# A change to a kernel

A Trainium2 kernel in Tile for eight cores. Each change is traced through the code before it is run; then its result is given, and at the end why.

## The inputs

From the reference program:

~~~python
kernel_name = 'mk_adaln_d1_jaxref_r4_e1bc7a'
_drawn_inputs = setup_float32
def setup_float32(seed: int=0):
    np.random.seed(seed)
    _w = jnp.asarray
    def _L0_attn_setup():
        import jax, jax.numpy as jnp
        import numpy as np
        B, S, HID = (4, 256, 256)
        H, D = (16, 64)
        NEG_INF = -10000000000.0
        def rope_alternate(inputs, position, min_timescale=1.0, max_timescale=10000.0):
            d = inputs.shape[-1]
            half = d // 2
            fraction = 2.0 * jnp.arange(half, dtype=jnp.float32) / d
            timescale = min_timescale * (max_timescale / min_timescale) ** fraction
            sinusoid = position[:, :, None, None] / timescale
            sin, cos = (jnp.sin(sinusoid), jnp.cos(sinusoid))
            first, second = jnp.split(inputs, 2, axis=-1)
            return jnp.concatenate([(first * cos - second * sin).astype(inputs.dtype), (second * cos + first * sin).astype(inputs.dtype)], axis=-1)
        key = jax.random.key(0)
        k1, k2, k3 = jax.random.split(key, 3)
        x = jax.random.normal(k1, (B, S, HID), dtype=jnp.float32)
        wqkv = jax.random.normal(k2, (HID, 3 * H * D), dtype=jnp.float32) * (1.0 / np.sqrt(HID))
        wo = jax.random.normal(k3, (H * D, HID), dtype=jnp.float32) * (1.0 / np.sqrt(H * D))
        return {'x': x, 'wqkv': wqkv, 'wo': wo}
    _L0_attn_in = _L0_attn_setup()
    def _L0_ffn_setup():
        import jax, jax.numpy as jnp
        import numpy as np
        NUM_EXPERTS = 8
        HIDDEN = 256
        FFN = 1024
        BATCH = 2
        SEQ = 512
        key = jax.random.key(0)
        k_x, k_g, k_u, k_d = jax.random.split(key, 4)
        scale_in = 1.0 / np.sqrt(HIDDEN)
        scale_mid = 1.0 / np.sqrt(FFN)
        return {'hidden_states': jax.random.normal(k_x, (BATCH, SEQ, HIDDEN), dtype=jnp.float32), 'Wg': jax.random.normal(k_g, (NUM_EXPERTS, HIDDEN, FFN), dtype=jnp.float32) * scale_in, 'Wu': jax.random.normal(k_u, (NUM_EXPERTS, HIDDEN, FFN), dtype=jnp.float32) * scale_in, 'Wd': jax.random.normal(k_d, (NUM_EXPERTS, FFN, HIDDEN), dtype=jnp.float32) * scale_mid}
    _L0_ffn_in = _L0_ffn_setup()
    _L0_c = _w((lambda *s: np.random.randn(*s).astype(np.float32) * 0.05)(8, 256))
    _L0_wmod = _w((lambda *s: np.random.randn(*s).astype(np.float32) * 0.05)(256, 6 * 256) * 256 ** (-0.5))
    _d = {'L0_attn_x': _L0_attn_in['x'], 'L0_attn_wqkv': _L0_attn_in['wqkv'], 'L0_attn_wo': _L0_attn_in['wo'], 'L0_ffn_Wg': _L0_ffn_in['Wg'], 'L0_ffn_Wu': _L0_ffn_in['Wu'], 'L0_ffn_Wd': _L0_ffn_in['Wd'], 'L0_c': _L0_c, 'L0_wmod': _L0_wmod}
    _x0 = _d['L0_attn_x']
    _d['L0_attn_x'] = jax.random.normal(jax.random.fold_in(jax.random.key(0), 1), (8, 512, 256), dtype=_x0.dtype)
    del _x0
    return _d
def setup_float32(seed=0):
    import zlib
    import numpy as np
    out = dict(_drawn_inputs(seed))
    spreads = {}
    factors = {}
    for name, (base, spread) in spreads.items():
        noise = np.random.default_rng([zlib.crc32(name.encode()), seed]).standard_normal(out[name].shape)
        drawn = base * np.exp(spread * noise) if base else spread * noise
        out[name] = jnp.asarray(drawn.astype(out[name].dtype))
    for name, factor in factors.items():
        out[name] = (out[name] * factor).astype(out[name].dtype)
    return out
def setup_inputs():
    return {k: jnp.asarray(v).astype(jnp.bfloat16) for k, v in setup_float32(0).items()}
~~~

## The kernel

This version passes the check below.

~~~python
import contextlib
import numpy as np
import ml_dtypes
import concourse.bass as bass
import concourse.tile as tile
from concourse import mybir
BF16 = mybir.dt.bfloat16
F32 = mybir.dt.float32
ALU = mybir.AluOpType
ACTF = mybir.ActivationFunctionType
P = 128
S = 512
NB = 4
HID = 256
KC = 2
H = 16
D = 64
FQ = H * D
E = 8
FFN = 1024
FT = FFN // P
EPS = 1e-5
def input_shard_spec():
    b = ("core_a", "core_b", "hbm")
    return {"L0_attn_x": (b, None, None), "L0_c": (b, None)}
def _rope_tables():
    half = D // 2
    fraction = 2.0 * np.arange(half, dtype=np.float64) / D
    timescale = 10000.0**fraction
    ang = np.arange(S, dtype=np.float64)[None, :] / timescale[:, None]
    cos, sin = np.cos(ang), np.sin(ang)
    ct = np.concatenate([cos] * 4, axis=0)
    st = np.concatenate([sin] * 4, axis=0)
    t = np.stack([ct, st, -st], axis=1).reshape(P, 3, 2, S // 2)
    return np.ascontiguousarray(t.transpose(0, 2, 1, 3)).reshape(P, 3 * S).astype(ml_dtypes.bfloat16)
class DstSplit:
    def __init__(self, halves):
        self.halves = halves
    def __getitem__(self, key):
        p, k, cols = key
        n = S // 2
        a = cols.start // n
        return self.halves[a][p, k, cols.start - a * n : cols.stop - a * n]
def kernel(tc, ins, outs):
    nc = tc.nc
    x_d, wqkv_d, wo_d = ins["L0_attn_x"], ins["L0_attn_wqkv"], ins["L0_attn_wo"]
    wg_d, wu_d, wd_d = ins["L0_ffn_Wg"], ins["L0_ffn_Wu"], ins["L0_ffn_Wd"]
    c_d, wmod_d = ins["L0_c"], ins["L0_wmod"]
    out = outs[0]
    rope_d = nc.inline_tensor(_rope_tables(), name="rope_tables")
    with contextlib.ExitStack() as stack:
        stack.enter_context(tc.manual_schedule())
        cp = stack.enter_context(tc.sbuf_pool(name="const", bufs=1))
        ps = stack.enter_context(tc.psum_pool(name="ps", bufs=1))
        def bank(tag, shape, dtype, bufs=1):
            return ps.tile(shape, dtype, name=tag, tag=tag, bufs=bufs)
        x_sb = cp.tile([P, NB, HID], BF16, name="x_sb")
        c_sb = cp.tile([P, KC], BF16, name="c_sb")
        wmod_sb = cp.tile([P, KC, 6 * HID], BF16, name="wmod_sb", tag="W6")
        wqkv_sb = cp.tile([P, KC, 3 * FQ], BF16, name="wqkv_sb", tag="W12")
        rope_sb = cp.tile([P, 2, 3, S // 2], BF16, name="rope_sb")
        wo_sb = cp.tile([P, FT, HID], BF16, name="wo_sb")
        def load_x(eng, hb):
            eng.dma_start(out=x_sb[:, 2 * hb : 2 * hb + 2], in_=x_d[0, hb * 256 : (hb + 1) * 256].rearrange("(i p) d -> p i d", p=P))
        def load_wmod(eng, lo, hi):
            eng.dma_start(out=wmod_sb[:, :, lo:hi], in_=wmod_d[:, lo:hi].rearrange("(k p) f -> p k f", p=P))
        def load_wqkv(eng, lo, hi):
            eng.dma_start(out=wqkv_sb[:, :, lo:hi], in_=wqkv_d[:, lo:hi].rearrange("(k p) f -> p k f", p=P))
        def load_rope(a):
            nc.sync.dma_start(out=rope_sb[:, a], in_=rope_d[:, a * 3 * S // 2 : (a + 1) * 3 * S // 2].rearrange("p (t s) -> p t s", t=3))
        load_x(nc.sync, 0)
        nc.scalar.dma_start(out=c_sb[:], in_=c_d[0].rearrange("(k p) -> p k", p=P))
        load_wmod(nc.sync, 0, 512)
        load_wqkv(nc.sync, FQ, FQ + S)
        load_wqkv(nc.sync, 0, S)
        load_rope(0)
        load_wqkv(nc.sync, FQ + S, 2 * FQ)
        load_wqkv(nc.sync, S, FQ)
        load_x(nc.sync, 1)
        load_wqkv(nc.sync, 2 * FQ, 3 * FQ)
        load_wmod(nc.sync, 512, 1536)
        load_rope(1)
        nc.sync.dma_start(out=wo_sb[:], in_=wo_d.rearrange("(k p) f -> p k f", p=P))
        wg_sb = [cp.tile([P, KC, FFN], BF16, name=f"wg{e}") for e in range(E)]
        wu_sb = [cp.tile([P, KC, FFN], BF16, name=f"wu{e}") for e in range(E)]
        wd_sb = [cp.tile([P, FT, HID], BF16, name=f"wd{e}") for e in range(E)]
        def load_expert(e, what):
            dst, src = ((wg_sb, wg_d), (wu_sb, wu_d), (wd_sb, wd_d))[what]
            nc.sync.dma_start(out=dst[e][:], in_=src[e].rearrange("(k p) f -> p k f", p=P))
        for what in range(3):
            load_expert(0, what)
        wsrc = cp.tile([P, S], BF16, name="wsrc", tag="M1")
        keep = lambda n=1: warm_up(n, None)
        nc.vector.memset(wsrc[:], 0.0)
        ident = cp.tile([P, P], BF16, name="ident")
        nc.gpsimd.memset(ident[:], 0.0)
        nc.gpsimd.affine_select(out=ident[:], in_=ident[:], compare_op=ALU.not_equal, fill=1.0, base=0, pattern=[[-1, P]], channel_multiplier=1)
        mask = cp.tile([P, S], BF16, name="mask")
        nc.gpsimd.memset(mask[:], 0.0)
        nc.gpsimd.affine_select(out=mask[:, S - P : S], in_=mask[:, S - P : S], compare_op=ALU.is_ge, fill=-8e10, base=0, pattern=[[-1, P]], channel_multiplier=1)
        mhalf = cp.tile([P, NB], F32, name="mhalf")
        nc.gpsimd.memset(mhalf[:], -0.5)
        wk = stack.enter_context(tc.sbuf_pool(name="work", bufs=2))
        st = cp.tile([P, NB, 6], F32, name="st")
        mv = cp.tile([P, 2, NB, 2], F32, name="mv")
        rs = cp.tile([P, 2, NB], F32, name="rs")
        def layer_norm_T(src, blocks, dstT, which):
            layer_norm_stats(src, blocks, which)
            layer_norm_apply(src, blocks, dstT, which)
        def layer_norm_stats(src, blocks, which):
            b0, b1 = blocks[0], blocks[-1] + 1
            for b in blocks:
                sb = wk.tile([P, 6], F32, name="bst", tag="bst")
                nc.vector.bn_stats(sb[:], src[:, b, :])
                nc.vector.bn_aggr(mv[:, which, b, :], sb[:])
            nc.vector.tensor_scalar(rs[:, which, b0:b1], in0=mv[:, which, b0:b1, 1], scalar1=EPS, scalar2=None, op0=ALU.add)
            nc.gpsimd.tensor_tensor(rs[:, which, b0:b1], in0=rs[:, which, b0:b1], in1=mhalf[:, b0:b1], op=ALU.pow)
        def layer_norm_x(src, b, which, tag="mx"):
            xn = wk.tile([P, HID], BF16, name="xn")
            nc.vector.tensor_scalar(xn[:], in0=src[:, b, :], scalar1=mv[:, which, b, 0:1], scalar2=rs[:, which, b : b + 1], op0=ALU.subtract, op1=ALU.mult)
            tp = bank(tag, [P, KC, P], BF16, 2 if tag in "gu" else 1)
            for k in range(KC):
                nc.tensor.transpose(tp[:, k, :], xn[:, k * P : (k + 1) * P], ident[:])
            return tp
        def layer_norm_affine(tp, b, dstT, which, on_dve=False):
            for k in range(KC):
                if on_dve:
                    nc.vector.tensor_scalar(dstT[:, k, b * P : (b + 1) * P], in0=tp[:, k, :], scalar1=modT[which][:, 2 + k : 3 + k], scalar2=modT[which][:, k : k + 1], op0=ALU.mult, op1=ALU.add)
                    continue
                nc.scalar.activation(dstT[:, k, b * P : (b + 1) * P], tp[:, k, :], ACTF.Identity, scale=modT[which][:, 2 + k : 3 + k], bias=modT[which][:, k : k + 1])
        def layer_norm_apply(src, blocks, dstT, which, tag="mx"):
            for b in blocks:
                layer_norm_affine(layer_norm_x(src, b, which, tag), b, dstT, which)
        HS = S // 2
        qT = [cp.tile([P, H // 4, 2, HS], BF16, name=f"qT{a}") for a in range(2)]
        kT = [cp.tile([P, H // 4, 2, HS], BF16, name=f"kT{a}") for a in range(2)]
        v_sb = [cp.tile([P, H, D + 1], BF16, name=f"v{b}", tag=f"v{b}") for b in range(NB)]
        for b in range(NB):
            nc.gpsimd.memset(v_sb[b][:, :, D : D + 1], 1.0)
        hT = [cp.tile([P, KC, HS], BF16, name=f"hT{a}") for a in range(2)]
        h2T = [cp.tile([P, KC, HS], BF16, name=f"h2T{a}") for a in range(2)]
        x1 = [cp.tile([P, HID], F32, name=f"x1{b}") for b in range(NB)]
        def qk_unit(a, which, tg, dve_add=False, tag="g"):
            dst, base = ((kT[a], FQ), (qT[a], 0))[which]
            A = bank(tag, [P, 2, HS], F32, 2)
            for s_ in range(2):
                c0 = base + (2 * tg + s_) * P
                for k in range(KC):
                    nc.tensor.matmul(A[:, s_, :], lhsT=wperm[:, k, c0 : c0 + P], rhs=hT[a][:, k, :], start=(k == 0), stop=(k == KC - 1))
            a_sb = wk.tile([P, 2, HS], BF16, name="a_sb", tag="hh", bufs=4)
            nc.scalar.copy(a_sb[:], A[:])
            def rope():
                t1 = wk.tile([P, 2, HS], BF16, name="t1", tag="s")
                t2 = wk.tile([P, 2, HS], BF16, name="t2", tag="u_sb")
                nc.vector.tensor_tensor(t1[:], in0=a_sb[:], in1=rope_sb[:, a, 0, :].unsqueeze(1).to_broadcast([P, 2, HS]), op=ALU.mult)
                nc.vector.tensor_tensor(t2[:], in0=a_sb[:], in1=rope_sb[:, a, 1:3, :], op=ALU.mult)
                (nc.vector if dve_add else nc.gpsimd).tensor_tensor(dst[:, tg, :, :], in0=t1[:], in1=t2[:, ::-1, :], op=ALU.add)
            return rope
        def v_unit(b, hh):
            a = b // 2
            vp = bank("g", [P, S], F32, 2)
            for k in range(KC):
                nc.tensor.matmul(vp[:], lhsT=hT[a][:, k, (b % 2) * P : (b % 2 + 1) * P], rhs=wqkv_sb[:, k, 2 * FQ + hh * S : 2 * FQ + (hh + 1) * S], start=(k == 0), stop=(k == KC - 1))
            eng = nc.scalar.copy if b < 2 or (b + hh) % 2 else nc.vector.tensor_copy
            eng(v_sb[b][:, hh * 8 : (hh + 1) * 8, :D], vp[:].rearrange("p (h d) -> p h d", d=D))
        GH = 4
        class Attn:
            def __init__(self, i, wide):
                self.i, self.W = i, (i + 1) * P
                self.wide = wide
                self.nmax = wk.tile([P, H], F32, name="nmax")
                self.rc = wk.tile([P, H], F32, name="rc")
                self.cx = wk.tile([P, H, D], BF16, name="cx", bufs=1)
                self.lgs, self.mls, self.pTs, self.cps = {}, {}, {}, {}
            def mx(self, shape, dtype):
                return bank("acc" if self.wide and shape[1] == GH else "mx", shape, dtype)
            def lg(self, p):
                i, W = self.i, self.W
                if i == 0 and p in (1, 3):
                    banks = [bank(t, [P, S], F32) for t in ("mx", "acc")]
                elif self.wide and p % 2:
                    banks = [bank("u", [P, S], F32, 2) for _ in range(2)]
                else:
                    banks = [bank(f"lg{o}", [P, S], F32) for o in range(2)]
                tg, j0 = p // 2, (p % 2) * 2
                for half in range((i + 2) // 2):
                    c0, c1 = half * HS, min(W, (half + 1) * HS)
                    for s_ in range(2):
                        for o in range(2):
                            r0 = (j0 + o) * 32
                            nc.tensor.matmul(banks[o][:, c0:c1], lhsT=qT[i // 2][r0 : r0 + 32, tg, s_, (i % 2) * P : (i % 2 + 1) * P], rhs=kT[half][r0 : r0 + 32, tg, s_, : c1 - c0], start=(s_ == 0), stop=(s_ == 1), tile_position=(r0, 0))
                self.lgs[p] = banks
            def ttr(self, p):
                W = self.W
                if self.wide:
                    pair = wk.tile([P, 2, HS], F32, name="mlp", tag="ml")
                    tiles = [pair[:, o, :] for o in range(2)]
                else:
                    tiles = [wk.tile([P, S], F32, name="ml", tag="ml") for o in range(2)]
                for o, lg in enumerate(self.lgs.pop(p)):
                    h = 2 * p + o
                    nc.vector.tensor_tensor_reduce(out=tiles[o][:, :W], in0=lg[:, :W], in1=mask[:, S - W : S], scale=-0.125, scalar=3.0e38, op0=ALU.add, op1=ALU.min, accum_out=self.nmax[:, h : h + 1])
                    self.mls[h] = tiles[o]
            def ex(self, p):
                i, W = self.i, self.W
                if p % 2 == 0:
                    self.pr = wk.tile([P, GH, W], BF16, name="pr", tag="pr")
                for o in range(2):
                    h = 2 * p + o
                    nc.scalar.activation(self.pr[:, h % GH, :], self.mls.pop(h)[:, :W], ACTF.Exp, scale=-1.0, bias=self.nmax[:, h : h + 1])
                if p % 2:
                    pT = wk.tile([P, GH * (i + 1), P], BF16, name="pT", tag="t" if self.wide and p % 4 == 1 else "pT")
                    nc.sync.dma_start_transpose(pT[:], self.pr[:].rearrange("p g w -> p (g w)"))
                    next_load(self, p)
                    self.pTs[p // 2] = pT
            def pv(self, g, tag=None):
                i, pT = self.i, self.pTs.pop(g)
                cps = bank(tag, [P, GH, D + 1], F32) if tag else self.mx([P, GH, D + 1], F32)
                for j in range(GH):
                    h = g * GH + j
                    for kb in range(i + 1):
                        nc.tensor.matmul(cps[:, j, :], lhsT=pT[:, j * (i + 1) + kb, :], rhs=v_sb[kb][:, h, :], start=(kb == 0), stop=(kb == i))
                self.cps[g] = cps
            def cxn(self, g):
                cps = self.cps.pop(g)
                sl = slice(g * GH, (g + 1) * GH)
                nc.vector.reciprocal(self.rc[:, sl], cps[:, :, D])
                nc.vector.tensor_tensor(self.cx[:, sl, :], in0=cps[:, :, :D], in1=self.rc[:, sl].unsqueeze(2).to_broadcast([P, GH, D]), op=ALU.mult)
            def ctp(self, g):
                cxf = self.cx[:].rearrange("p h d -> p (h d)")
                ctp = self.mx([P, 2, P], BF16)
                if g == 0:
                    self.cxT = wk.tile([P, FT, P], BF16, name="cxT", bufs=1)
                for k in range(2):
                    nc.tensor.transpose(ctp[:, k, :], cxf[:, (2 * g + k) * P : (2 * g + k + 1) * P], ident[:])
                nc.scalar.copy(self.cxT[:, 2 * g : 2 * g + 2], ctp[:])
            def wo(self):
                i = self.i
                wop = bank("u", [P, HID], F32, 2) if self.wide else bank("mx", [P, HID], F32)
                for k in range(FT):
                    nc.tensor.matmul(wop[:], lhsT=self.cxT[:, k, :], rhs=wo_sb[:, k, :], start=(k == 0), stop=(k == FT - 1))
                self.wop = wop
            def res(self):
                i, wop = self.i, self.wop
                nc.vector.tensor_tensor(x1[i][:], in0=wop[:], in1=x_sb[:, i, :], op=ALU.add)
                layer_norm_stats(X1(), [i], 1)
        class X1:
            def __getitem__(self, key):
                return x1[key[1]][:, :]
        LAG = 2
        class Ffn:
            def __init__(self, a, acc):
                self.a, self.acc = a, acc
                self.pairs = [(e, f) for e in range(E) for f in range(0, FT, 2)]
                self.hh = {}
            def up(self, n):
                e, f = self.pairs[n]
                g = bank("g", [P, 2, HS], F32, 2)
                u = bank("u", [P, 2, HS], F32, 2)
                for dstp, w in ((g, wg_sb[e]), (u, wu_sb[e])):
                    for j in range(2):
                        for k in range(KC):
                            nc.tensor.matmul(dstp[:, j, :], lhsT=w[:, k, (f + j) * P : (f + j + 1) * P], rhs=h2T[self.a][:, k, :], start=(k == 0), stop=(k == KC - 1))
                self.g, self.u = g, u
                self.t = wk.tile([P, 2, HS], F32, name="t")
                nc.scalar.activation(self.t[:], g[:], ACTF.Tanh, scale=0.5)
            def gate(self, n, pool_h):
                s = wk.tile([P, 2, HS], BF16, name="s")
                hh = wk.tile([P, 2, HS], BF16, name="hh", bufs=4)
                if pool_h:
                    u_sb = wk.tile([P, 2, HS], BF16, name="u_sb")
                    nc.scalar.copy(u_sb[:], self.u[:])
                nc.vector.scalar_tensor_tensor(s[:], in0=self.t[:], scalar=1.0, in1=self.g[:], op0=ALU.add, op1=ALU.mult)
                if pool_h:
                    nc.gpsimd.tensor_tensor(hh[:], in0=s[:], in1=u_sb[:], op=ALU.mult)
                else:
                    nc.vector.tensor_tensor(hh[:], in0=s[:], in1=self.u[:], op=ALU.mult)
                self.hh[n] = hh
            def down(self, n):
                if n < 0:
                    return
                e, f = self.pairs[n]
                hh = self.hh.pop(n)
                for j in range(2):
                    for b in range(2):
                        nc.tensor.matmul(self.acc[:, b, :], lhsT=hh[:, j, b * P : (b + 1) * P], rhs=wd_sb[e][:, f + j, :], start=(n == 0 and j == 0 and b == 0), stop=(n == len(self.pairs) - 1 and j == 1), skip_group_check=True)
        def finish(a, acc):
            mine = cp.tile([P, 2, HID], BF16, name=f"mine{a}", tag=f"M{a}")
            for b in range(2):
                tmp = wk.tile([P, HID], F32, name="tmp2", tag="tmp", bufs=1)
                nc.vector.tensor_tensor(tmp[:], in0=acc[:, b, :], in1=gates[:, 1, :], op=ALU.mult)
                nc.vector.tensor_tensor(mine[:, b, :], in0=tmp[:], in1=x1[2 * a + b][:], op=ALU.add)
            every = cp.tile([P, 8, 2 * HID], BF16, name=f"every{a}", tag=("W12", "W8")[a])
            with tc.collective(replica_groups=[list(range(8))], shared_outs=[every[:]], sems=1) as cc:
                (recv,) = cc.sems
                inc = cc.remote_dma_broadcast_einops(every[:], mine[:].rearrange("p b d -> p (b d)"), remote_sem=recv, repeat="R p f -> S p R f")
                cc.wait_inc(recv, inc, acquire=[every[:]])
            for r in range(8):
                nc.sync.dma_start(out=out[r, a * HS : (a + 1) * HS].rearrange("(i p) d -> p i d", p=P), in_=every[:, r, :].rearrange("p (i d) -> p i d", i=2))
        warm = bank("acc", [P, S], F32)
        def warm_up(n, warm=warm):
            warm = warm or bank("g", [P, S], F32, 2)
            for _ in range(n):
                nc.tensor.matmul(warm[:], lhsT=wsrc[:, :P], rhs=wsrc[:], start=True, stop=True)
        warm_up(8)
        layer_norm_stats(x_sb, [0, 1], 0)
        sc = cp.tile([P, KC], BF16, name="sc")
        scb = cp.tile([P, 2, KC, P], BF16, name="scb", tag="M0")
        modT = [cp.tile([P, 4], F32, name=f"modT{j}") for j in range(2)]
        gates = cp.tile([P, 2, HID], F32, name="gates")
        if True:
            th = wk.tile([P, KC], F32, name="th", bufs=1)
            nc.scalar.activation(th[:], c_sb[:], ACTF.Tanh, scale=0.5)
            tw = wk.tile([P, KC], F32, name="tw", bufs=1)
            nc.vector.scalar_tensor_tensor(tw[:], in0=th[:], scalar=1.0, in1=c_sb[:], op0=ALU.add, op1=ALU.mult)
            nc.vector.tensor_scalar(sc[:], in0=tw[:], scalar1=0.5, scalar2=None, op0=ALU.mult)
            lo = wk.tile([P, KC], F32, name="lo", bufs=1)
            nc.vector.scalar_tensor_tensor(lo[:], in0=tw[:], scalar=0.5, in1=sc[:], op0=ALU.mult, op1=ALU.subtract)
            nc.vector.tensor_copy(scb[:, 0], sc[:].unsqueeze(2).to_broadcast([P, KC, P]))
            nc.vector.tensor_copy(scb[:, 1], lo[:].unsqueeze(2).to_broadcast([P, KC, P]))
        def mod_columns(j0, vecs):
            mp = bank("mx", [P, 4], F32)
            for j, vec in enumerate(vecs):
                for hh in range(KC):
                    for k in range(KC):
                        nc.tensor.matmul(mp[:, 2 * j + hh : 2 * j + hh + 1], lhsT=wmod_sb[:, k, vec * HID + hh * P : vec * HID + hh * P + P], rhs=sc[:, k : k + 1], start=(k == 0), stop=(k == KC - 1))
            m = modT[j0 // 4]
            nc.vector.tensor_copy(m[:, 0:2], mp[:, 0:2])
            nc.vector.tensor_scalar(m[:, 2:4], in0=mp[:, 2:4], scalar1=1.0, scalar2=None, op0=ALU.add)
        mod_columns(0, (0, 1))
        warm_up(3)
        tps = [layer_norm_x(x_sb, b, 0, f"lg{b}") for b in range(2)]
        warm_up(4)
        wperm = cp.tile([P, KC, 2 * FQ], BF16, name="wperm", tag="W8")
        def build_wperm(base, hf, eng):
            c0 = base + hf * S
            for k in range(KC):
                src = wqkv_sb[:, k, c0 : c0 + S].rearrange("p (g j s c) -> p s g j c", g=2, j=4, s=2)
                dst = wperm[:, k, c0 : c0 + S].rearrange("p (g s j c) -> p s g j c", g=2, s=2, j=4)
                for s_ in range(2):
                    eng.tensor_copy(dst[:, s_], src[:, s_])
        def gate_mm(j):
            vec = (2, 5)[j]
            gp = bank("g", [P, HID], F32, 2)
            for q in range(2):
                for k in range(KC):
                    nc.tensor.matmul(gp[:], lhsT=scb[:, q, k, :], rhs=wmod_sb[:, k, vec * HID : (vec + 1) * HID], start=(q == 0 and k == 0), stop=(q == 1 and k == KC - 1))
            nc.scalar.copy(gates[:, j, :], gp[:])
        def gate_fix(j):
            g_ = gates[:, j, :]
            sg = wk.tile([P, HID], F32, name="sg", tag="tmp", bufs=1)
            nc.gpsimd.tensor_scalar(sg[:], in0=g_, scalar1=0.0, scalar2=2.0, op0=ALU.is_ge, op1=ALU.mult)
            nc.gpsimd.tensor_scalar(sg[:], in0=sg[:], scalar1=-1.0, scalar2=None, op0=ALU.add)
            nc.gpsimd.tensor_tensor(g_, in0=sg[:], in1=g_, op=ALU.mult)
            nc.gpsimd.tensor_scalar(g_, in0=g_, scalar1=0.25, scalar2=(1.0 if j == 0 else 0.5), op0=ALU.max, op1=ALU.mult)
            nc.gpsimd.tensor_tensor(g_, in0=sg[:], in1=g_, op=ALU.mult)
        def fold_gate():
            for k in range(0, FT, 2):
                w = wo_sb[:, k : k + 2, :]
                nc.gpsimd.tensor_tensor(w, in0=w, in1=gates[:, 0, :].unsqueeze(1).to_broadcast([P, 2, HID]), op=ALU.mult)
        loads = [(e, w) for e in range(1, E) for w in range(3)]
        def next_load(at, p):
            n = (1, 1, 2, 2)[at.i]
            if at.i == 1 and p > 3:
                n = 0
            for _ in range(n):
                if loads:
                    load_expert(*loads.pop(0))
        build_wperm(FQ, 0, nc.vector)
        build_wperm(0, 0, nc.gpsimd)
        build_wperm(FQ, 1, nc.gpsimd)
        build_wperm(0, 1, nc.gpsimd)
        for b in range(2):
            layer_norm_affine(tps[b], b, DstSplit(hT), 0, b == 1)
        K, Q = 0, 1
        pend = []
        def unit(a, which, tg, dve_add=False, tag="g"):
            pend.append(qk_unit(a, which, tg, dve_add, tag))
        def flush(n=1):
            for _ in range(n):
                if pend:
                    pend.pop(0)()
        at0, at1 = Attn(0, True), Attn(1, True)
        ats = [(at0, p) for p in range(8)] + [(at1, p) for p in range(8)]
        def lg_idx(n):
            if n < 16:
                ats[n][0].lg(ats[n][1])
        unit(0, K, 0, True)
        unit(0, Q, 0, True, "u")
        flush()
        unit(0, K, 1)
        flush()
        unit(0, Q, 1, False, "u")
        lg_idx(0)
        flush()
        unit(0, K, 2, True)
        lg_idx(1)
        flush()
        unit(0, Q, 2, False, "u")
        at0.ttr(0)
        at0.ex(0)
        flush()
        unit(0, K, 3)
        at0.ttr(1)
        at0.ex(1)
        flush()
        lg_idx(2)
        unit(0, Q, 3, False, "u")
        lg_idx(3)
        at0.ttr(2)
        at0.ex(2)
        flush()
        v_unit(0, 0)
        at0.ttr(3)
        at0.ex(3)
        flush()
        lg_idx(4)
        v_unit(0, 1)
        lg_idx(5)
        seq = {}
        def at_idx(n, *fns):
            seq.setdefault(n, []).extend(fns)
        layer_norm_stats(x_sb, [2, 3], 0)
        at_idx(4, lambda: at0.pv(0), lambda: v_unit(1, 0))
        at_idx(5, lambda: at0.cxn(0), lambda: mod_columns(4, (3, 4)), lambda: gate_mm(0), lambda: gate_fix(0))
        at_idx(6, lambda: at0.pv(1), lambda: v_unit(1, 1), fold_gate)
        at_idx(7, lambda: at0.cxn(1), lambda: at0.ctp(0), keep)
        at_idx(8, lambda: at0.pv(2), lambda: layer_norm_apply(x_sb, [2], DstSplit(hT), 0, "g"), keep)
        at_idx(9, lambda: at0.cxn(2), lambda: at0.ctp(1), keep)
        at_idx(10, lambda: at0.pv(3), lambda: layer_norm_apply(x_sb, [3], DstSplit(hT), 0, "g"), keep)
        at_idx(11, lambda: at0.cxn(3), lambda: at0.ctp(2), keep)
        at_idx(12, keep, lambda: unit(1, K, 0))
        at_idx(13, lambda: at1.pv(0), lambda: at0.ctp(3), keep)
        at_idx(14, lambda: unit(1, Q, 0), lambda: at1.cxn(0))
        at_idx(15, lambda: at0.wo(), flush)
        for n in range(4, 16):
            at, p = ats[n]
            at.ttr(p)
            lg_idx(n + 2)
            at.ex(p)
            for fn in seq.get(n, []):
                fn()
        at1.pv(1, "lg0")
        at0.res()
        at1.ctp(0)
        at1.cxn(1)
        unit(1, K, 1)
        flush()
        at1.pv(2, "lg1")
        layer_norm_apply(X1(), [0], DstSplit(h2T), 1, "g")
        unit(1, Q, 1, False, "u")
        at1.cxn(2)
        at1.ctp(1)
        at1.pv(3, "acc")
        flush()
        at1.cxn(3)
        v_unit(2, 0)
        at1.ctp(2)
        at1.ctp(3)
        at1.wo()
        at1.res()
        v_unit(2, 1)
        flush()
        unit(1, K, 2)
        v_unit(3, 0)
        layer_norm_apply(X1(), [1], DstSplit(h2T), 1)
        flush()
        v_unit(3, 1)
        acc = bank("acc", [P, 2, HID], F32)
        fa = Ffn(0, acc)
        at2 = Attn(2, False)
        at3 = Attn(3, False)
        NP = len(fa.pairs)
        front, back = {}, {}
        def at_slot(d, n, fn):
            d.setdefault(n, []).append(fn)
        steps = []
        for at in (at2, at3):
            for p in range(8):
                steps.append((at, p))
        for m, (at, p) in enumerate(steps):
            n = int(m * 26 / 16)
            at_slot(back, n, lambda at=at, p=p: (at.lg(p), at.ttr(p)))
            at_slot(front, n + 1, lambda at=at, p=p: at.ex(p))
            if p % 2:
                at_slot(back, n + 4, lambda at=at, p=p: (at.pv(p // 2), at.cxn(p // 2)))
                at_slot(back, n + 5, lambda at=at, p=p: at.ctp(p // 2))
            if p == 7:
                at_slot(back, n + 6, lambda at=at: (at.wo(), at.res()))
        at_slot(back, 25, lambda: layer_norm_apply(X1(), [2], DstSplit(h2T), 1))
        at_slot(back, 1, lambda: (unit(1, Q, 2), flush()))
        at_slot(back, 3, lambda: (unit(1, K, 3), flush()))
        at_slot(back, 5, lambda: (unit(1, Q, 3), flush()))
        for n in range(NP):
            fa.up(n)
            for fn in front.pop(n, []):
                fn()
            fa.gate(n, n % 4 != 3)
            fa.down(n - LAG)
            for fn in back.pop(n, []):
                fn()
        for n in range(NP - LAG, NP):
            fa.down(n)
        for d in (front, back):
            for n in sorted(d):
                for fn in d[n]:
                    fn()
        layer_norm_apply(X1(), [3], DstSplit(h2T), 1)
        acc_a, acc = acc, bank("lg0", [P, 2, HID], F32)
        fb = Ffn(1, acc)
        gate_mm(1)
        gate_fix(1)
        for n in range(NP):
            fb.up(n)
            fb.gate(n, False)
            fb.down(n - LAG)
            if n == 6:
                finish(0, acc_a)
        for n in range(NP - LAG, NP):
            fb.down(n)
        finish(1, acc)
~~~

## The check

Each version is built for the chip and then run in the instruction-level simulator with its race detector on. The run must end, and the outputs must be finite and agree with the reference within bounds. A version can fail by a data race, a semaphore race, a deadlock, NaN or inf, wrong values, a read of memory that it has not written, or a refusal by the build. The simulator fills memory that was never written with NaN and refuses most reads of bytes that still belong to an earlier tile. Tile gives a tile its slot at its first write; tiles of one tag take their slots in the order in which the code first writes them, while other ready work may be reordered; a deadlock over slots is found when the kernel is built.

## Change 1, to the kernel above

~~~diff
--- before.py
+++ after.py
@@ -34,13 +34,13 @@
     t = np.stack([ct, st, -st], axis=1).reshape(P, 3, 2, S // 2)
     return np.ascontiguousarray(t.transpose(0, 2, 1, 3)).reshape(P, 3 * S).astype(ml_dtypes.bfloat16)
 class DstSplit:
-    def __init__(self, halves):
-        self.halves = halves
+    def __init__(self, parts):
+        self.parts = parts
     def __getitem__(self, key):
         p, k, cols = key
-        n = S // 2
+        n = S // len(self.parts)
         a = cols.start // n
-        return self.halves[a][p, k, cols.start - a * n : cols.stop - a * n]
+        return self.parts[a][p, k, cols.start - a * n : cols.stop - a * n]
 def kernel(tc, ins, outs):
     nc = tc.nc
     x_d, wqkv_d, wo_d = ins["L0_attn_x"], ins["L0_attn_wqkv"], ins["L0_attn_wo"]
@@ -138,7 +138,7 @@
         for b in range(NB):
             nc.gpsimd.memset(v_sb[b][:, :, D : D + 1], 1.0)
         hT = [cp.tile([P, KC, HS], BF16, name=f"hT{a}") for a in range(2)]
-        h2T = [cp.tile([P, KC, HS], BF16, name=f"h2T{a}") for a in range(2)]
+        h2T = [cp.tile([P, KC, P], BF16, name=f"h2T{b}") for b in range(NB)]
         x1 = [cp.tile([P, HID], F32, name=f"x1{b}") for b in range(NB)]
         def qk_unit(a, which, tg, dve_add=False, tag="g"):
             dst, base = ((kT[a], FQ), (qT[a], 0))[which]
@@ -165,9 +165,9 @@
             eng(v_sb[b][:, hh * 8 : (hh + 1) * 8, :D], vp[:].rearrange("p (h d) -> p h d", d=D))
         GH = 4
         class Attn:
-            def __init__(self, i, wide):
+            def __init__(self, i, wide, late=99):
                 self.i, self.W = i, (i + 1) * P
-                self.wide = wide
+                self.wide, self.late = wide, late
                 self.nmax = wk.tile([P, H], F32, name="nmax")
                 self.rc = wk.tile([P, H], F32, name="rc")
                 self.cx = wk.tile([P, H, D], BF16, name="cx", bufs=1)
@@ -178,7 +178,7 @@
                 i, W = self.i, self.W
                 if i == 0 and p in (1, 3):
                     banks = [bank(t, [P, S], F32) for t in ("mx", "acc")]
-                elif self.wide and p % 2:
+                elif self.wide and p % 2 and p < self.late:
                     banks = [bank("u", [P, S], F32, 2) for _ in range(2)]
                 else:
                     banks = [bank(f"lg{o}", [P, S], F32) for o in range(2)]
@@ -249,26 +249,26 @@
                 return x1[key[1]][:, :]
         LAG = 2
         class Ffn:
-            def __init__(self, a, acc):
-                self.a, self.acc = a, acc
-                self.pairs = [(e, f) for e in range(E) for f in range(0, FT, 2)]
-                self.hh = {}
+            def __init__(self, units):
+                self.units = units
+                self.hh, self.acc = {}, {}
+                self.seen = {}
             def up(self, n):
-                e, f = self.pairs[n]
-                g = bank("g", [P, 2, HS], F32, 2)
-                u = bank("u", [P, 2, HS], F32, 2)
+                blk, e, f = self.units[n]
+                g = bank("g", [P, 4, P], F32, 2)
+                u = bank("u", [P, 4, P], F32, 2)
                 for dstp, w in ((g, wg_sb[e]), (u, wu_sb[e])):
-                    for j in range(2):
+                    for j in range(4):
                         for k in range(KC):
-                            nc.tensor.matmul(dstp[:, j, :], lhsT=w[:, k, (f + j) * P : (f + j + 1) * P], rhs=h2T[self.a][:, k, :], start=(k == 0), stop=(k == KC - 1))
+                            nc.tensor.matmul(dstp[:, j, :], lhsT=w[:, k, (f + j) * P : (f + j + 1) * P], rhs=h2T[blk][:, k, :], start=(k == 0), stop=(k == KC - 1))
                 self.g, self.u = g, u
-                self.t = wk.tile([P, 2, HS], F32, name="t")
+                self.t = wk.tile([P, 4, P], F32, name="t")
                 nc.scalar.activation(self.t[:], g[:], ACTF.Tanh, scale=0.5)
             def gate(self, n, pool_h):
-                s = wk.tile([P, 2, HS], BF16, name="s")
-                hh = wk.tile([P, 2, HS], BF16, name="hh", bufs=4)
+                s = wk.tile([P, 4, P], BF16, name="s")
+                hh = wk.tile([P, 4, P], BF16, name="hh", bufs=4)
                 if pool_h:
-                    u_sb = wk.tile([P, 2, HS], BF16, name="u_sb")
+                    u_sb = wk.tile([P, 4, P], BF16, name="u_sb")
                     nc.scalar.copy(u_sb[:], self.u[:])
                 nc.vector.scalar_tensor_tensor(s[:], in0=self.t[:], scalar=1.0, in1=self.g[:], op0=ALU.add, op1=ALU.mult)
                 if pool_h:
@@ -279,24 +279,36 @@
             def down(self, n):
                 if n < 0:
                     return
-                e, f = self.pairs[n]
+                blk, e, f = self.units[n]
                 hh = self.hh.pop(n)
-                for j in range(2):
-                    for b in range(2):
-                        nc.tensor.matmul(self.acc[:, b, :], lhsT=hh[:, j, b * P : (b + 1) * P], rhs=wd_sb[e][:, f + j, :], start=(n == 0 and j == 0 and b == 0), stop=(n == len(self.pairs) - 1 and j == 1), skip_group_check=True)
-        def finish(a, acc):
-            mine = cp.tile([P, 2, HID], BF16, name=f"mine{a}", tag=f"M{a}")
-            for b in range(2):
+                a = blk // 2
+                first = a not in self.acc
+                if first:
+                    self.acc[a] = bank(("acc", "lg0")[a], [P, 2, HID], F32)
+                self.seen[blk] = self.seen.get(blk, 0) + 1
+                for j in range(4):
+                    nc.tensor.matmul(self.acc[a][:, blk % 2, :], lhsT=hh[:, j, :], rhs=wd_sb[e][:, f + j, :], start=(first and j == 0), stop=(self.seen[blk] == 2 * E and j == 3), skip_group_check=True)
+        mines = {}
+        def finish_blocks(acc, blocks, tag, last=False):
+            nb = len(blocks)
+            a = blocks[0] // 2
+            if a not in mines:
+                mines[a] = cp.tile([P, 2, HID], BF16, name=f"mine{a}", tag=f"M{a}")
+            c0 = blocks[0] % 2
+            mine = mines[a][:, c0 : c0 + nb, :]
+            for b in blocks:
                 tmp = wk.tile([P, HID], F32, name="tmp2", tag="tmp", bufs=1)
-                nc.vector.tensor_tensor(tmp[:], in0=acc[:, b, :], in1=gates[:, 1, :], op=ALU.mult)
-                nc.vector.tensor_tensor(mine[:, b, :], in0=tmp[:], in1=x1[2 * a + b][:], op=ALU.add)
-            every = cp.tile([P, 8, 2 * HID], BF16, name=f"every{a}", tag=("W12", "W8")[a])
+                nc.vector.tensor_tensor(tmp[:], in0=acc[:, b % 2, :], in1=gates[:, 1, :], op=ALU.mult)
+                nc.vector.tensor_tensor(mines[a][:, b % 2, :], in0=tmp[:], in1=x1[b][:], op=ALU.add)
+            every = cp.tile([P, 8, nb * HID], BF16, name=f"every{blocks[0]}", tag=tag)
             with tc.collective(replica_groups=[list(range(8))], shared_outs=[every[:]], sems=1) as cc:
                 (recv,) = cc.sems
-                inc = cc.remote_dma_broadcast_einops(every[:], mine[:].rearrange("p b d -> p (b d)"), remote_sem=recv, repeat="R p f -> S p R f")
+                inc = cc.remote_dma_broadcast_einops(every[:], mine.rearrange("p b d -> p (b d)"), remote_sem=recv, repeat="R p f -> S p R f")
                 cc.wait_inc(recv, inc, acquire=[every[:]])
-            for r in range(8):
-                nc.sync.dma_start(out=out[r, a * HS : (a + 1) * HS].rearrange("(i p) d -> p i d", p=P), in_=every[:, r, :].rearrange("p (i d) -> p i d", i=2))
+            r0 = blocks[0] * P
+            for q in range(2):
+                for b in range(nb):
+                    (nc.scalar if last and q else nc.sync).dma_start(out=out[q * 4 : q * 4 + 4, r0 + b * P : r0 + (b + 1) * P].rearrange("r p d -> p r d"), in_=every[:, q * 4 : q * 4 + 4, b * HID : (b + 1) * HID])
         warm = bank("acc", [P, S], F32)
         def warm_up(n, warm=warm):
             warm = warm or bank("g", [P, S], F32, 2)
@@ -361,8 +373,6 @@
         loads = [(e, w) for e in range(1, E) for w in range(3)]
         def next_load(at, p):
             n = (1, 1, 2, 2)[at.i]
-            if at.i == 1 and p > 3:
-                n = 0
             for _ in range(n):
                 if loads:
                     load_expert(*loads.pop(0))
@@ -380,7 +390,7 @@
             for _ in range(n):
                 if pend:
                     pend.pop(0)()
-        at0, at1 = Attn(0, True), Attn(1, True)
+        at0, at1 = Attn(0, True), Attn(1, True, 4)
         ats = [(at0, p) for p in range(8)] + [(at1, p) for p in range(8)]
         def lg_idx(n):
             if n < 16:
@@ -421,101 +431,86 @@
         def at_idx(n, *fns):
             seq.setdefault(n, []).extend(fns)
         layer_norm_stats(x_sb, [2, 3], 0)
+        gate_mm(0)
+        gate_fix(0)
+        fold_gate()
         at_idx(4, lambda: at0.pv(0), lambda: v_unit(1, 0))
-        at_idx(5, lambda: at0.cxn(0), lambda: mod_columns(4, (3, 4)), lambda: gate_mm(0), lambda: gate_fix(0))
-        at_idx(6, lambda: at0.pv(1), lambda: v_unit(1, 1), fold_gate)
+        at_idx(5, lambda: at0.cxn(0), lambda: mod_columns(4, (3, 4)))
+        at_idx(6, lambda: at0.pv(1), lambda: v_unit(1, 1))
         at_idx(7, lambda: at0.cxn(1), lambda: at0.ctp(0), keep)
-        at_idx(8, lambda: at0.pv(2), lambda: layer_norm_apply(x_sb, [2], DstSplit(hT), 0, "g"), keep)
+        at_idx(8, lambda: at0.pv(2), keep)
         at_idx(9, lambda: at0.cxn(2), lambda: at0.ctp(1), keep)
-        at_idx(10, lambda: at0.pv(3), lambda: layer_norm_apply(x_sb, [3], DstSplit(hT), 0, "g"), keep)
-        at_idx(11, lambda: at0.cxn(3), lambda: at0.ctp(2), keep)
-        at_idx(12, keep, lambda: unit(1, K, 0))
-        at_idx(13, lambda: at1.pv(0), lambda: at0.ctp(3), keep)
-        at_idx(14, lambda: unit(1, Q, 0), lambda: at1.cxn(0))
-        at_idx(15, lambda: at0.wo(), flush)
-        for n in range(4, 16):
+        at_idx(10, lambda: at0.pv(3), lambda: at0.ctp(2), keep)
+        at_idx(11, lambda: at0.cxn(3), lambda: at0.ctp(3), keep)
+        at_idx(12, lambda: at0.wo(), lambda: layer_norm_apply(x_sb, [2], DstSplit(hT), 0, "g"), keep)
+        at_idx(13, lambda: at0.res(), lambda: unit(1, K, 0), lambda: layer_norm_apply(X1(), [0], DstSplit(h2T), 1))
+        NIDX = 14
+        for n in range(4, NIDX):
             at, p = ats[n]
             at.ttr(p)
-            lg_idx(n + 2)
+            if n + 2 < NIDX:
+                lg_idx(n + 2)
             at.ex(p)
             for fn in seq.get(n, []):
                 fn()
-        at1.pv(1, "lg0")
-        at0.res()
-        at1.ctp(0)
-        at1.cxn(1)
-        unit(1, K, 1)
-        flush()
-        at1.pv(2, "lg1")
-        layer_norm_apply(X1(), [0], DstSplit(h2T), 1, "g")
-        unit(1, Q, 1, False, "u")
-        at1.cxn(2)
-        at1.ctp(1)
-        at1.pv(3, "acc")
-        flush()
-        at1.cxn(3)
-        v_unit(2, 0)
-        at1.ctp(2)
-        at1.ctp(3)
-        at1.wo()
-        at1.res()
-        v_unit(2, 1)
-        flush()
-        unit(1, K, 2)
-        v_unit(3, 0)
-        layer_norm_apply(X1(), [1], DstSplit(h2T), 1)
-        flush()
-        v_unit(3, 1)
-        acc = bank("acc", [P, 2, HID], F32)
-        fa = Ffn(0, acc)
-        at2 = Attn(2, False)
-        at3 = Attn(3, False)
-        NP = len(fa.pairs)
+        at0.wide = at1.wide = False
+        at2, at3 = Attn(2, False), Attn(3, False)
+        FS = [0, 4]
+        units = [(0, e, f) for e in range(6) for f in FS] + [(1, e, f) for e in range(6) for f in FS]
+        units += [(b, e, f) for e in (6, 7) for b in (0, 1) for f in FS]
+        units += [(b, e, f) for b in (2, 3) for e in range(E) for f in FS]
+        ffn = Ffn(units)
+        NP = len(units)
         front, back = {}, {}
-        def at_slot(d, n, fn):
-            d.setdefault(n, []).append(fn)
-        steps = []
-        for at in (at2, at3):
+        def at_slot(d, n, *fns):
+            d.setdefault(n, []).extend(fns)
+        def pair(at, p, n):
+            at_slot(back, n, lambda: (at.lg(p), at.ttr(p)))
+            at_slot(front, n + 1, lambda: at.ex(p))
+        def fin(at, g, n):
+            at_slot(back, n, lambda: (at.pv(g), at.cxn(g)))
+            at_slot(back, n + 1, lambda: at.ctp(g))
+        def close(at, i, n):
+            at_slot(back, n, lambda: (at.wo(), at.res()))
+            at_slot(back, n + 2, lambda: layer_norm_apply(X1(), [i], DstSplit(h2T), 1))
+        def qk(which, tg, n):
+            at_slot(back, n, lambda: (unit(1, which, tg, False, "gu"[which]), flush()))
+        pair(at1, 6, 0)
+        pair(at1, 7, 1)
+        fin(at1, 0, 0)
+        fin(at1, 1, 2)
+        fin(at1, 2, 4)
+        fin(at1, 3, 6)
+        close(at1, 1, 8)
+        at_slot(back, 1, lambda: flush(), lambda: layer_norm_apply(x_sb, [3], DstSplit(hT), 0))
+        qk(Q, 0, 3)
+        qk(K, 1, 5)
+        qk(Q, 1, 7)
+        qk(K, 2, 9)
+        qk(Q, 2, 11)
+        qk(K, 3, 13)
+        qk(Q, 3, 15)
+        for n, (b, hh) in zip((4, 6, 20, 22), ((2, 0), (2, 1), (3, 0), (3, 1))):
+            at_slot(back, n, lambda b=b, hh=hh: v_unit(b, hh))
+        s2 = [8, 9, 10, 11, 13, 14, 16, 17]
+        s3 = [19, 21, 23, 24, 26, 27, 29, 30]
+        for at, sl in ((at2, s2), (at3, s3)):
             for p in range(8):
-                steps.append((at, p))
-        for m, (at, p) in enumerate(steps):
-            n = int(m * 26 / 16)
-            at_slot(back, n, lambda at=at, p=p: (at.lg(p), at.ttr(p)))
-            at_slot(front, n + 1, lambda at=at, p=p: at.ex(p))
-            if p % 2:
-                at_slot(back, n + 4, lambda at=at, p=p: (at.pv(p // 2), at.cxn(p // 2)))
-                at_slot(back, n + 5, lambda at=at, p=p: at.ctp(p // 2))
-            if p == 7:
-                at_slot(back, n + 6, lambda at=at: (at.wo(), at.res()))
-        at_slot(back, 25, lambda: layer_norm_apply(X1(), [2], DstSplit(h2T), 1))
-        at_slot(back, 1, lambda: (unit(1, Q, 2), flush()))
-        at_slot(back, 3, lambda: (unit(1, K, 3), flush()))
-        at_slot(back, 5, lambda: (unit(1, Q, 3), flush()))
+                pair(at, p, sl[p])
+                if p % 2:
+                    fin(at, p // 2, sl[p] + 4)
+            close(at, at.i, sl[7] + 6)
+        at_slot(back, 33, lambda: gate_mm(1), lambda: gate_fix(1))
+        at_slot(back, 42, lambda: finish_blocks(ffn.acc[0], [0, 1], "W12"))
+        at_slot(back, 51, lambda: finish_blocks(ffn.acc[1], [2], "W8"))
         for n in range(NP):
-            fa.up(n)
-            for fn in front.pop(n, []):
+            ffn.up(n)
+            for fn in front.get(n, []):
                 fn()
-            fa.gate(n, n % 4 != 3)
-            fa.down(n - LAG)
-            for fn in back.pop(n, []):
+            ffn.gate(n, n < 36 and n % 4 != 3)
+            ffn.down(n - LAG)
+            for fn in back.get(n, []):
                 fn()
         for n in range(NP - LAG, NP):
-            fa.down(n)
-        for d in (front, back):
-            for n in sorted(d):
-                for fn in d[n]:
-                    fn()
-        layer_norm_apply(X1(), [3], DstSplit(h2T), 1)
-        acc_a, acc = acc, bank("lg0", [P, 2, HID], F32)
-        fb = Ffn(1, acc)
-        gate_mm(1)
-        gate_fix(1)
-        for n in range(NP):
-            fb.up(n)
-            fb.gate(n, False)
-            fb.down(n - LAG)
-            if n == 6:
-                finish(0, acc_a)
-        for n in range(NP - LAG, NP):
-            fb.down(n)
-        finish(1, acc)
+            ffn.down(n)
+        finish_blocks(ffn.acc[1], [3], "W6", True)
~~~

### Trace

1. The diff, in order.
- `DstSplit`: `n = S // len(self.parts)`; two parts give 256 columns, four give 128.
- `h2T`: four tiles `[P, KC, P]` instead of two `[P, KC, HS]`.
- `Attn`: a new `late`; at1 (late=4) takes `lg0`/`lg1` instead of the `u` pair for p=5 and 7.
- `Ffn`: a `units` list of (blk, e, f); `g`, `u`, `t`, `s` and `hh` become `[P, 4, P]`; accumulators are on tags `acc` and `lg0`.
- `finish_blocks`: `mines` on M0/M1, `every` on W12, W8 and W6; output DMAs cover four ranks each.
- `next_load`: the stop for at1 with p > 3 is removed.
- The `at_idx` table: gate work earlier, layer norm of blocks 2 and 3 moved, loop cut to n=13.
- One 64-unit main loop with new slots, replacing two 32-pair loops.

2. Do the two `DstSplit` users still hit the right columns? With hT, block 3 covers 384:512, so a=1 and the slice is 128:256. With h2T, a=3 and the slice is 0:128. The `n = S // len(self.parts)` line closes this.

3. Does each accumulator keep its sums? `start=(first and j == 0)` fires once per bank. `[P, 2, HID]` F32 is 2048 bytes, one bank. The Trainium skill's PSUM page says a first matmul clears the bits of the whole bank, and later ones overwrite where the bit is clear. Block 1 (first down at n=14) and block 3 (first down at n=50) therefore overwrite, then add. acc[1] first takes `lg0` at down(32), n=34, after the last at3 `ttr` at back 30. The accumulators hold.

4. Can `lg(5)` of at1 ever get its banks? At n=11 it asks for `lg0`/`lg1`, held by p=4, whose reader `ttr(4)` is emitted at n=12. On the Vector queue before it stand `ttr(3)` and `cxn(3)`. The latter needs `pv(3)` of n=10, which precedes lg(5) on the Tensor queue. `ttr(4)` needs an `ml` slot, freed by `ex(2)` at n=10. No cycle appears here.

5. Tag `t` has two slots, and at1's pT for groups 0 and 2 hold both when `up(0)` writes its `t`. Group 0 is released by `pv(0)` at back 0, later on the Tensor queue behind `lg(6)`. `lg(6)` needs p=5's banks, read at n=13. `pv(0)` needs `mx`, released by activations ahead of the Tanh. The Tanh waits and then proceeds. `t` of unit 1 can take the slot that `gate(0)` frees, if slots come from a free pool. No certain cycle is shown.

6. Who writes hT[1] before it is read? Previously blocks 2 and 3 were applied at indices 8 and 10, and `unit(1, K, 0)` ran at 12. Now index 12 holds `layer_norm_apply(x_sb, [2], DstSplit(hT), 0, "g")`, index 13 holds `unit(1, K, 0)`, and block 3 comes only at back slot 1: `flush(), lambda: layer_norm_apply(x_sb, [3], DstSplit(hT), 0)`.
`qk_unit` reads `rhs=hT[a][:, k, :]`, that is all 256 columns for a=1. Columns 0:128 come from block 2. Columns 128:256 have no writer anywhere earlier: each hT tile has its own name, and the only other `DstSplit(hT)` writes are blocks 0 and 1, which go to hT[0].
Could a later write repair the key? `flush()` at back 1 applies rope to the `a_sb` already copied from the matmul, and K tg=0 is not computed again. So `unit(1, K, 0)` reads never-written bytes in every schedule that keeps code order for dependencies. Tile tracks dependencies in code order, so the later write becomes a write after this read.

7. Are the expert weights loaded before use? `loads` is ordered 1g, 1u, 1d, 2g, 2u, 2d, 3g, 3u, 3d, 4g and so on. `next_load` is called only for odd p. at0 pops four. at1 pops one each at p=1, 3 and 5 (n=9, 11, 13). That is seven before the main loop, ending with 3g.
Front 2, `ex(7)` of at1, pops 3u. The next odd pair is at2 p=1 at s2[1]=9, so front 10 pops 3d and 4g.
Units run (0,0,0), (0,0,4), (0,1,0) and so on to expert 5 at units 10 and 11. `up(6)` reads wg3 and wu3, which are loaded. `down(6)` runs at n=8 and reads `wd_sb[3]`, whose first write is emitted at front 10. `up(8)` at n=8 reads `wg_sb[4]` and `wu_sb[4]`. The first is loaded at front 10 and the second at front 12, from at2 p=3 at slot 11.
The count again: 4 + 3 + 1 = 8 loads by n=8, the last being index 7, 3u. The finding stands: expert 4's tiles are read before any write to them exists in the code. This is a second, independent read of unwritten memory.

8. Remaining places. h2T[0] is written at index 13, before unit 0. h2T[1] is written at back 10, before unit 12. h2T[2] comes at 25, before 32. h2T[3] comes at 38, before 48. modT[1] is made at index 5.
`scb` (M0) is last read by `gate_mm(1)` at 33, before mine0 at 42. `wsrc` (M1) is last read by a `keep` at index 12. `every3` needs 8·256·2 = 4096 bytes under W6's 6144. `wperm` (W8) is last read at back 15, and `every2` follows at 51. Block 2 finishes with down(47) at n=49, before its read at 51. These close.

9. Which is met first? The hT[1] read at n=13 comes before the main loop and is certain. The reads of expert 4 and of wd3 at n=8 of the main loop are equally certain in code order, and a builder that objects to a tile with no slot might report them earlier. All are reads of bytes never written. The simulator's fill of those bytes is NaN, but the read comes first. Neither slot question in steps 4 and 5 is needed for failure. The forecast is a read of unwritten memory.

Verdict before the run: it reads memory that it has not written, or goes out of bounds (chance of passing: 2 in 100).

### Result

The version read memory that it had not written, or went out of bounds.

~~~text
concourse.bass_interp.WorkerFailure: Worker process crashed during simulation: 1 (exit code 1), 2 (exit code 1), 3 (exit code 1), 4 (exit code 1), 5 (exit code 1), 6 (exit code 1), 7 (exit code 1), 8 (exit code 1)
Worker 1 raised RuntimeError: Attempt to read data for sbuf tensor hT1_181 (id: 51) accessed memory that's partially uninitialized
(The other workers' errors are in this exception's `raised`, and on stderr.)
~~~

## Trying a fix

Step 6 found it: the message's hT1_181 is hT[1], partially uninitialized because block 3's columns are absent when `unit(1, K, 0)` reads them. The repair must put that unit after the layer norm at back 1. Step 7's late expert loads are the same slip and need two loads per call.

~~~diff
--- before.py
+++ after.py
@@ -373,5 +373,5 @@
         loads = [(e, w) for e in range(1, E) for w in range(3)]
         def next_load(at, p):
-            n = (1, 1, 2, 2)[at.i]
+            n = 2
             for _ in range(n):
                 if loads:
@@ -444,5 +444,5 @@
         at_idx(11, lambda: at0.cxn(3), lambda: at0.ctp(3), keep)
         at_idx(12, lambda: at0.wo(), lambda: layer_norm_apply(x_sb, [2], DstSplit(hT), 0, "g"), keep)
-        at_idx(13, lambda: at0.res(), lambda: unit(1, K, 0), lambda: layer_norm_apply(X1(), [0], DstSplit(h2T), 1))
+        at_idx(13, lambda: at0.res(), lambda: layer_norm_apply(X1(), [0], DstSplit(h2T), 1))
         NIDX = 14
         for n in range(4, NIDX):
@@ -483,5 +483,6 @@
         fin(at1, 3, 6)
         close(at1, 1, 8)
-        at_slot(back, 1, lambda: flush(), lambda: layer_norm_apply(x_sb, [3], DstSplit(hT), 0))
+        at_slot(back, 1, lambda: layer_norm_apply(x_sb, [3], DstSplit(hT), 0))
+        qk(K, 0, 1)
         qk(Q, 0, 3)
         qk(K, 1, 5)
~~~

Both halves of hT[1] are written before K group 0 at back 1, well before at2's first logits at back 8. Fourteen loads precede the main loop and sixteen stand after front 2, covering experts 1 to 5; expert 7 is complete at front 15, before unit 28. The moved unit takes `g` and `hh` slots as the later `qk(K, ...)` calls do. The residual risk is a hidden race in the three collectives or a slot cycle. Chance of passing: 86 in 100.

The patched version passed the check.

The run confirms the two mends together; neither was tested alone, and the patched version was not run on a chip. The patch cures the fault: both halves of hT[1] have writers before the first reader. The cause's "must put that unit after the layer norm at back 1" is too strong: block 3's apply could instead precede the unit at index 13 (not run). Nor do the expert loads need two per call: any schedule that puts each expert's loads before its first use in code order would do, such as extra `load_expert` calls ahead of the main loop (not run). Given up are K group 0's early place and the slower spacing of the expert loads.

## Why change 1 failed

The rule is the check's: bytes never written must as a rule not be read by a matmul, and a later write in code order cannot serve an earlier read. The first kernel applied blocks 2 and 3 at indices 8 and 10, before the key unit at 12.

A chip would be harmed (not run). K group 0 is not recomputed. Block 3's keys for heads 0 to 3 would come from stale bytes.

The trace in hindsight. Step 6 decided it, and its reading holds. The load count of step 7 recounts: 4 + 3 + 1 = 8, ending with 3u, while `up(8)` and `down(6)` at n=8 need 4g, 4u and 3d. No run shows that second fault alone: the first stopped before it, and the patched version mends both. Step 9's "might report them earlier" was a guess; the run reported hT1. Step 5 rested on "if slots come from a free pool". The two-slot `t` lines stand unchanged in the patched version, which passed, so that doubt closes there, as does step 4's on `lg0`/`lg1`.

To carry over. When a change moves the writers of a shared tile to later slots, or its readers to earlier ones, list for each reader the column range it takes and check that every part has been written earlier in code order. Where loads are popped from a list, count the pops made before each first use.
